# A change to a kernel

A Trainium2 kernel in Tile. Each change is traced through the code before it is run; then its result is given, and at the end why.

## The inputs

From the reference program:

~~~python
kernel_name = 'mk_recurrent_d1_jaxref_r4_987214'
_drawn_inputs = setup_inputs
def setup_inputs(seed: int=0):
    np.random.seed(seed)
    _w = jnp.asarray
    def _L0_attn_setup():
        import jax, jax.numpy as jnp
        import numpy as np
        import math
        FACTOR = 1
        key = jax.random.key(seed)
        x = jax.random.normal(key, (8, 128, 1024), dtype=jnp.float32)
        return {'x': x}
    _L0_attn_in = _L0_attn_setup()
    def _L0_ffn_setup():
        import jax, jax.numpy as jnp
        import numpy as np
        LORA_SCALING = 1.0 / 2.0
        def _qlora_linear(x, wq, A, B):
            w = jnp.tile(wq, (1, 4))
            base = x @ w.T
            lora = x @ A.T @ B.T
            return base + lora * LORA_SCALING
        key = jax.random.key(seed)
        ks = jax.random.split(key, 10)
        d, h, r = (1024, 2752, 2)
        return {'x': jax.random.normal(ks[0], (16, 1, d), dtype=jnp.float32), 'w1q': jax.random.normal(ks[1], (h, d // 4), dtype=jnp.float32) * 0.02, 'a1': jax.random.normal(ks[2], (r, d), dtype=jnp.float32) * 0.02, 'b1': jax.random.normal(ks[3], (h, r), dtype=jnp.float32) * 0.02, 'w3q': jax.random.normal(ks[4], (h, d // 4), dtype=jnp.float32) * 0.02, 'a3': jax.random.normal(ks[5], (r, d), dtype=jnp.float32) * 0.02, 'b3': jax.random.normal(ks[6], (h, r), dtype=jnp.float32) * 0.02, 'w2q': jax.random.normal(ks[7], (d, h // 4), dtype=jnp.float32) * 0.02, 'a2': jax.random.normal(ks[8], (r, h), dtype=jnp.float32) * 0.02, 'b2': jax.random.normal(ks[9], (d, r), dtype=jnp.float32) * 0.02}
    _L0_ffn_in = _L0_ffn_setup()
    _d = {'L0_attn_x': _L0_attn_in['x'], 'L0_ffn_w1q': _L0_ffn_in['w1q'], 'L0_ffn_a1': _L0_ffn_in['a1'], 'L0_ffn_b1': _L0_ffn_in['b1'], 'L0_ffn_w3q': _L0_ffn_in['w3q'], 'L0_ffn_a3': _L0_ffn_in['a3'], 'L0_ffn_b3': _L0_ffn_in['b3'], 'L0_ffn_w2q': _L0_ffn_in['w2q'], 'L0_ffn_a2': _L0_ffn_in['a2'], 'L0_ffn_b2': _L0_ffn_in['b2']}
    _x0 = _d['L0_attn_x']
    _d['L0_attn_x'] = jax.random.normal(jax.random.fold_in(jax.random.key(seed), 1), (2, 2048, 1024), dtype=_x0.dtype)
    del _x0
    return _d
def setup_inputs(seed=0):
    import zlib
    import numpy as np
    out = dict(_drawn_inputs(seed))
    spreads = {}
    factors = {'L0_ffn_a1': 8.0,
     'L0_ffn_b1': 8.0,
     'L0_ffn_a3': 8.0,
     'L0_ffn_b3': 8.0,
     'L0_ffn_a2': 8.0,
     'L0_ffn_b2': 8.0}
    for name, (base, spread) in spreads.items():
        noise = np.random.default_rng([zlib.crc32(name.encode()), seed]).standard_normal(out[name].shape)
        drawn = base * np.exp(spread * noise) if base else spread * noise
        out[name] = jnp.asarray(drawn.astype(out[name].dtype))
    for name, factor in factors.items():
        out[name] = (out[name] * factor).astype(out[name].dtype)
    return out
~~~

## The kernel

This version passes the check below.

~~~python
from contextlib import ExitStack
import concourse.bass as bass
import concourse.tile as tile
from concourse import mybir
from concourse._compat import with_exitstack
from concourse.masks import make_identity
F32 = mybir.dt.float32
U32 = mybir.dt.uint32
I32 = mybir.dt.int32
AF = mybir.ActivationFunctionType
ALU = mybir.AluOpType
L = 1024
H = 2752
Q1 = L // 4
Q2 = H // 4
TOP = 6
EPS = 1e-5
P = 128
RT = 4
NR = RT * P
NC = 6
NL = 129
FULL = 5
REST = Q2 - FULL * P
QF = FULL * P
MID = 2 * FULL
STEPS = MID + 1 + RT
ROLLS = 5
LEAD = 4
@with_exitstack
def block_kernel(ctx: ExitStack, tc: tile.TileContext, x, w13t, w5t, w2t, a13, b13, a2t, tf, ti, pick, out):
    nc = tc.nc
    rows = x.shape[0]
    macros = rows // NR
    def pool(name, bufs, space=None):
        kw = {} if space is None else {"space": space}
        return ctx.enter_context(tc.tile_pool(name=name, bufs=bufs, **kw))
    const = pool("const", 1)
    p1 = pool("p1", 1)
    p2 = pool("p2", 2)
    p3 = pool("p3", 3)
    p5 = pool("p5", ROLLS)
    small = pool("small", 3)
    keep = pool("keep", 9)
    dram = pool("dram", 9, bass.MemoryType.DRAM)
    ps = pool("ps", 7, bass.MemoryType.PSUM)
    psu = pool("psu", 1, bass.MemoryType.PSUM)
    def bank(name):
        return ps.tile([P, 512], F32, tag="ps", name=name)
    ident = const.tile([P, P], F32)
    base = const.tile([P, 1], I32)
    basef = const.tile([P, 1], F32)
    mhalf = const.tile([P, 1], F32)
    tf_sb = const.tile([P, 8, P], F32)
    ti_sb = const.tile([P, 6, NL], F32)
    w13_sb = const.tile([P, FULL, 4, 2, 2, P], F32)
    w5_sb = const.tile([P, 2, 4, P], F32)
    w2_sb = const.tile([P, NC, L], F32)
    b13_sb = const.tile([P, 2 * FULL + 1, P], F32)
    a2_sb = const.tile([P, 4 * NC, 2], F32)
    a13_sb = const.tile([P, 8, 32], F32)
    pick_sb = const.tile([P, P], F32)
    b = const.tile([P, 513], F32, name="b")
    def constants():
        nc.gpsimd.memset(mhalf, -0.5)
        nc.gpsimd.memset(b[:, 512:513], 0.0)
        make_identity(nc, ident)
        nc.gpsimd.iota(base, pattern=[[0, 1]], base=0, channel_multiplier=2 * L)
    def fold_b(b, bcs):
        at = lambda first, par, n: bass.AP(b.tensor, b.offset + first, [list(b.ap[0]), [par, 2], [n, P]])
        nc.gpsimd.tensor_tensor(bcs[:, 0:2, :], at(0, 1, 2), at(512, -1, -2), ALU.subtract)
        nc.gpsimd.tensor_tensor(bcs[:, 2:4, :], at(2, -1, 2), at(510, 1, -2), ALU.add)
    def fold_a(a, yc):
        half = lambda lo: a[:, lo : lo + 256].rearrange("p (n o) -> p o n", o=2)
        nc.vector.tensor_tensor(yc[:, 0:2, :], half(0), half(256), ALU.add)
        nc.vector.tensor_tensor(yc[:, 2:4, :], half(0), half(256), ALU.subtract)
    def fold_lora(nat):
        pairs = p1.tile([P, 2, 8, 4], F32, tag="e2", name="a_pairs")
        nc.gpsimd.tensor_tensor(pairs, nat[:, 0], nat[:, 1], ALU.add)
        nc.gpsimd.memset(a13_sb, 0.0)
        whole = p1.tile([P, 8, 4], F32, tag="o2", name="a_whole")
        nc.gpsimd.tensor_tensor(whole[:, :2], pairs[:, 0, :2], pairs[:, 1, :2], ALU.add)
        nc.gpsimd.tensor_tensor(whole[:, 2:], pairs[:, 0, 2:], pairs[:, 1, 2:], ALU.subtract)
        nc.scalar.activation(a13_sb[:, :, :4], whole, AF.Copy, scale=0.125)
    class Corr:
        def __init__(self, m):
            self.m, self.x, self.scratch, self.parts, self.lag, self.w = m, {}, {}, {}, {}, None
        def load(self, r, pool=None, tag="x"):
            row = (self.m * RT + r) * P
            self.x[r] = (pool or p3).tile([P, L], F32, tag=tag, name=f"x_{self.m}_{r}")
            nc.sync.dma_start(self.x[r], x[row : row + P, :])
        def stats(self, r):
            n, xt = f"{self.m}_{r}", self.x[r]
            stats = small.tile([P, 2, 6], F32, tag="stats", name=f"stats_{n}")
            for h in range(2):
                nc.vector.bn_stats(stats[:, h, :], xt[:, h * 512 : (h + 1) * 512])
            mv = small.tile([P, 2], F32, tag="mv", name=f"mv_{n}")
            nc.vector.bn_aggr(mv, stats)
            var = small.tile([P, 1], F32, tag="var", name=f"var_{n}")
            nc.vector.tensor_scalar(var, mv[:, 1:2], EPS, None, ALU.add)
            rstd = small.tile([P, 1], F32, tag="rstd", name=f"rstd_{n}")
            nc.gpsimd.tensor_tensor(rstd, var, mhalf, ALU.pow)
            self.parts[r] = (mv, rstd)
        def norm(self, r, tags=("yc", "bcs")):
            n, xt = f"{self.m}_{r}", self.x[r]
            mv, rstd = self.parts[r]
            nc.vector.tensor_scalar(xt, xt, mv[:, 0:1], rstd, ALU.subtract, ALU.mult)
            a = p1.tile([P, 512], F32, tag="a", name=f"a_{n}")
            yc = p1.tile([P, 4, P], F32, tag=tags[0], name=f"yc_{n}")
            bcs = p1.tile([P, 4, P], F32, tag=tags[1], name=f"bcs_{n}")
            nc.vector.tensor_tensor(a, xt[:, :512], xt[:, 512:], ALU.add)
            fold_a(a, yc)
            nc.gpsimd.tensor_tensor(b[:, :512], xt[:, :512], xt[:, 512:], ALU.subtract)
            fold_b(b[:, :], bcs)
            self.parts[r] = (yc, bcs)
        def save(self, r):
            scr = dram.tile([P, 2 * L], F32, tag="scr", name=f"scr_{self.m}_{r}")
            xt = self.x.pop(r)
            nc.sync.dma_start(scr[:, :L], xt)
            nc.sync.dma_start(scr[:, L:], xt)
            self.scratch[r] = scr
        def turn(self, r):
            m = self.m
            if r == 0:
                self.yT = p2.tile([P, 2, NR], F32, tag="yT", name=f"yT_{m}")
                self.cT = p1.tile([P, 2, NR], F32, tag="cT", name=f"cT_{m}")
                self.bT = p1.tile([P, 4, NR], F32, tag="bT", name=f"bT_{m}")
            cols = slice(r * P, (r + 1) * P)
            for i, src in enumerate(self.parts.pop(r)):
                t = bank(f"t{i}_{m}_{r}")
                for k in range(4):
                    nc.tensor.transpose(t[:, k * P : (k + 1) * P], src[:, k, :], ident)
                t3 = t.rearrange("p (k n) -> p k n", k=4)
                if i == 0:
                    nc.scalar.copy(self.yT[:, :, cols], t3[:, 0:2, :])
                    nc.scalar.copy(self.cT[:, :, cols], t3[:, 2:4, :])
                else:
                    nc.scalar.copy(self.bT[:, :, cols], t3)
        def lora_sum(self):
            acc = bank(f"ua_{self.m}")
            src = [self.yT[:, k, :] for k in range(2)] + [self.cT[:, k, :] for k in range(2)]
            src += [self.bT[:, k, :] for k in range(4)]
            for half in range(2):
                for g in range(4):
                    k = 4 * half + g
                    nc.tensor.matmul(
                        acc[32 * g : 32 * g + 32, :], lhsT=a13_sb[:, k, :], rhs=src[k], start=(half == 0), stop=(half == 1)
                    )
            self.some = p1.tile([P, NR], F32, tag="us", name=f"us_{self.m}")
            nc.scalar.copy(self.some, acc)
        def lora_spread(self):
            acc = bank(f"u_{self.m}")
            nc.tensor.matmul(acc, lhsT=pick_sb, rhs=self.some, start=True, stop=True)
            self.u = p2.tile([P, NR], F32, tag="u", name=f"u_{self.m}")
            nc.scalar.copy(self.u, acc)
        def power(self, g):
            m = self.m
            src = (self.yT, self.cT, self.bT[:, 0:2, :], self.bT[:, 2:4, :])[g]
            e, o = bank(f"fe_{m}_{g}"), bank(f"fo_{m}_{g}")
            nc.tensor.matmul(e, lhsT=tf_sb[:, 2 * g, :], rhs=src[:, 0, :], start=True, stop=True)
            nc.tensor.matmul(o, lhsT=tf_sb[:, 2 * g + 1, :], rhs=src[:, 1, :], start=True, stop=True)
            if g == 0:
                self.pwy = p1.tile([P, 2, NR], F32, tag="pwy", name=f"pwy_{m}")
                to = self.pwy
            else:
                to = src
            ec = p1.tile([P, NR], F32, tag="ec", name=f"ec_{m}_{g}")
            e2 = p1.tile([P, NR], F32, tag="e2", name=f"e2_{m}_{g}")
            o2 = p1.tile([P, NR], F32, tag="o2", name=f"o2_{m}_{g}")
            nc.scalar.copy(ec, e)
            nc.scalar.activation(e2, e, AF.Square)
            nc.scalar.activation(o2, o, AF.Square)
            nc.vector.tensor_tensor(to[:, 1, :], ec, o, ALU.mult)
            nc.gpsimd.tensor_tensor(to[:, 0, :], e2, o2, ALU.add)
            if g == 3:
                nc.gpsimd.tensor_tensor(self.bT[:, 0:2, :], self.bT[:, 0:2, :], to, ALU.add)
        def lags(self, r):
            n = f"{self.m}_{r}"
            cols = slice(r * P, (r + 1) * P)
            pw = [t[:, k, cols] for t in (self.pwy, self.cT, self.bT) for k in range(2)]
            even, odd = bank(f"e_{n}"), bank(f"o_{n}")
            for acc, parts in ((odd, (2,)), (even, (0, 1))):
                for par in range(2):
                    for g in parts:
                        k = 2 * g + 1 - par
                        nc.tensor.matmul(
                            acc[:, par * NL : (par + 1) * NL], lhsT=pw[k], rhs=ti_sb[:, k, :],
                            start=(g == parts[0]), stop=(g == parts[-1]),
                        )
            oc = p1.tile([P, 2 * NL], F32, tag="oc", name=f"oc_{n}")
            nc.scalar.copy(oc, odd[:, : 2 * NL])
            corr = p1.tile([P, L], F32, tag="corr", name=f"corr_{n}")
            lag_at = lambda first, par, step, count: bass.AP(
                corr.tensor, corr.offset + first, [list(corr.ap[0]), [par, 2], [step, count]]
            )
            by_par = lambda t, count: t.rearrange("p (o n) -> p o n", o=2)[:, :, :count]
            nc.vector.tensor_tensor(
                lag_at(1, -1, 2, P), by_par(even[:, : 2 * NL], P), by_par(oc, P), ALU.add
            )
            nc.vector.tensor_tensor(
                lag_at(511, 1, -2, P), by_par(even[:, : 2 * NL], P), by_par(oc, P), ALU.subtract
            )
            nc.vector.tensor_tensor(corr[:, 256:257], even[:, 2 * NL - 1 : 2 * NL], oc[:, 2 * NL - 1 : 2 * NL], ALU.add)
            nc.scalar.copy(corr[:, 513:], bass.AP(corr.tensor, corr.offset + 511, [list(corr.ap[0]), [-1, 511]]))
            return corr
        def search(self, r, corr):
            n = f"{self.m}_{r}"
            if r == 0:
                self.top = small.tile([P, RT, 8], F32, tag="top", name=f"top_{self.m}")
            nc.vector.max(self.top[:, r, :], corr)
            where = small.tile([P, 8], U32, tag="where", name=f"where_{n}")
            nc.vector.max_index(where, self.top[:, r, :], corr)
            lag = keep.tile([P, 8], U32, tag="lag", name=f"lag_{n}")
            nc.vector.tensor_scalar(lag, where, float(L - 1), basef, ALU.min, ALU.add)
            self.lag[r] = lag
        def weights(self):
            m, top = self.m, self.top
            e = small.tile([P, RT, TOP], F32, tag="e", name=f"e6_{m}")
            total = small.tile([P, RT], F32, tag="total", name=f"total_{m}")
            first = bass.AP(top.tensor, top.offset, [list(top.ap[0]), [8, RT], [0, TOP]])
            nc.vector.tensor_tensor(e, top[:, :, :TOP], first, ALU.subtract)
            nc.scalar.activation(e, e, AF.Exp)
            nc.vector.reduce_sum(total, e, mybir.AxisListType.X)
            nc.vector.reciprocal(total, total)
            self.w = small.tile([P, RT, TOP], F32, tag="w", name=f"w_{m}")
            each = bass.AP(total.tensor, total.offset, [list(total.ap[0]), [1, RT], [0, TOP]])
            nc.vector.tensor_tensor(self.w, e, each, ALU.mult)
    class Gathers:
        def __init__(self):
            self.ready, self.flying, self.s = [], [], {}
        def add(self, st, r):
            self.ready += [(st, r, k) for k in range(TOP)]
        def begin(self):
            while self.ready and len(self.flying) < LEAD:
                st, r, k = self.ready.pop(0)
                g = p5.tile([P, L], F32, tag="roll", name=f"roll_{st.m}_{r}_{k}")
                nc.gpsimd.indirect_dma_start(
                    out=g, out_offset=None, in_=st.scratch[r].rearrange("p (n o) -> (p n) o", o=1),
                    in_offset=bass.IndirectOffsetOnAxis(ap=st.lag[r][:, k : k + 1], axis=0),
                )
                self.flying.append((st, r, k, g))
        def sum(self, count):
            for _ in range(count):
                if not self.flying:
                    self.begin()
                st, r, k, g = self.flying.pop(0)
                w = st.w[:, r, k : k + 1]
                if k == 0:
                    s = self.s[st.m, r] = p3.tile([P, L], F32, tag="s", name=f"s_{st.m}_{r}")
                    nc.scalar.activation(s, g, AF.Copy, scale=w)
                else:
                    s = self.s[st.m, r]
                    nc.vector.scalar_tensor_tensor(s, g, w, s, ALU.mult, ALU.add)
    class Ffn:
        def __init__(self, m, st):
            self.m, self.st = m, st
            self.zf = [p1.tile([P, NR], F32, tag=f"zf{c}", name=f"zf_{m}_{c}") for c in range(NC)]
            self.u2 = psu.tile([P, NR], F32, tag="u2", name=f"u2_{m}")
            self.zs, self.late = {}, []
        def lora_mm(self, acc, at, q):
            nc.tensor.matmul(acc, lhsT=b13_sb[at, q, :], rhs=self.st.u[at, :], start=False, stop=True)
        def a2(self, c, zs, rows):
            for j, z in enumerate(zs):
                nc.tensor.matmul(
                    self.u2[32 * j : 32 * j + 2, :], lhsT=a2_sb[:rows, 4 * c + j, :], rhs=z[:rows, :],
                    start=(c == 0), stop=(c == FULL),
                )
        def flush(self):
            while self.late:
                self.late.pop(0)()
        def up(self, c, pair, mid):
            accs = []
            for jj in range(2):
                j = 2 * pair + jj
                for wi in range(2):
                    acc = bank(f"gu_{self.m}_{c}_{j}_{wi}")
                    for k in range(2):
                        nc.tensor.matmul(
                            acc, lhsT=w13_sb[:, c, j, wi, k, :], rhs=self.st.yT[:, k, :], start=(k == 0), stop=False
                        )
                    accs.append(acc)
                if jj == 0:
                    self.flush()
                    mid()
            for i, acc in enumerate(accs):
                self.lora_mm(acc, slice(32 * i, 32 * i + 4), 2 * c + pair)
            zs = self.zs.setdefault(c, [])
            for jj in range(2):
                z = p5.tile([P, NR], F32, tag="z", name=f"z_{self.m}_{c}_{2 * pair + jj}")
                nc.scalar.activation(z, accs[2 * jj], AF.Silu)
                nc.vector.tensor_tensor(z, z, accs[2 * jj + 1], ALU.mult)
                zs.append(z)
            zf = self.zf[c]
            if pair == 0:
                nc.gpsimd.tensor_tensor(zf, zs[0], zs[1], ALU.add)
            else:
                nc.gpsimd.tensor_tensor(zf, zf, zs[2], ALU.add)
                nc.gpsimd.tensor_tensor(zf, zf, zs[3], ALU.add)
                self.late.append(lambda: self.a2(c, zs, P))
        def up_rest(self, mid):
            accs = []
            for j in range(4):
                acc = bank(f"gu_{self.m}_{FULL}_{j}")
                for k in range(2):
                    nc.tensor.matmul(acc, lhsT=w5_sb[:, k, j, :], rhs=self.st.yT[:, k, :], start=(k == 0), stop=False)
                accs.append(acc)
                if j == 1:
                    self.flush()
                    mid()
            for j, acc in enumerate(accs):
                self.lora_mm(acc, slice(32 * j, 32 * j + 4), 2 * FULL)
            zs = self.zs[FULL] = []
            for j, acc in enumerate(accs):
                z = p5.tile([P, NR], F32, tag="z", name=f"z_{self.m}_{FULL}_{j}")
                nc.scalar.activation(z[:64, :], acc[:64, :], AF.Silu)
                nc.vector.tensor_tensor(z[:64, :], z[:64, :], acc[64:, :], ALU.mult)
                zs.append(z)
            self.late.append(lambda: self.a2(FULL, zs, 64))
            last = self.zf[FULL]
            nc.gpsimd.tensor_tensor(last[:64, :], zs[0][:64, :], zs[1][:64, :], ALU.add)
            nc.gpsimd.tensor_tensor(last[:64, :], last[:64, :], zs[2][:64, :], ALU.add)
            nc.vector.tensor_tensor(last[:64, :], last[:64, :], zs[3][:64, :], ALU.add)
        def lora_mid(self):
            self.flush()
            last = self.zf[FULL]
            for j in range(4):
                nc.vector.scalar_tensor_tensor(
                    last[0:2, :], self.u2[32 * j : 32 * j + 2, :], 0.5, last[0:2, :], ALU.mult, ALU.add
                )
            nc.scalar.copy(last[64:, :], last[:64, :])
        def down(self, r, mid):
            row = (self.m * RT + r) * P
            xs = []
            for d in range(2):
                xt = p2.tile([P, 512], F32, tag="x2", name=f"x2_{self.m}_{r}_{d}")
                nc.sync.dma_start(xt, x[row : row + P, d * 512 : (d + 1) * 512])
                xs.append(xt)
            accs = [bank(f"y_{self.m}_{r}_{d}") for d in range(2)]
            rc = slice(r * P, (r + 1) * P)
            for d, acc in enumerate(accs):
                for c in range(FULL):
                    nc.tensor.matmul(
                        acc, lhsT=self.zf[c][:, rc], rhs=w2_sb[:, c, d * 512 : (d + 1) * 512], start=(c == 0), stop=False
                    )
                if d == 0:
                    if r == 0:
                        self.lora_mid()
                    mid()
            for d, acc in enumerate(accs):
                at = slice(64 * d, 64 * d + 64)
                nc.tensor.matmul(
                    acc, lhsT=self.zf[FULL][at, rc], rhs=w2_sb[at, FULL, d * 512 : (d + 1) * 512], start=False, stop=True
                )
            return accs, xs
        def out(self, r, accs, xs, s):
            row = (self.m * RT + r) * P
            last = self.m == macros - 1 and r == RT - 1
            for d in range(2):
                cols = slice(d * 512, (d + 1) * 512)
                g = p2.tile([P, 512], F32, tag="g", name=f"g_{self.m}_{r}_{d}")
                nc.scalar.activation(g, accs[d], AF.Silu)
                nc.vector.tensor_tensor(g, s[:, cols], g, ALU.mult)
                (nc.vector if last else nc.gpsimd).tensor_tensor(g, g, xs[d], ALU.add)
                nc.sync.dma_start(out[row : row + P, cols], g)
    def plan(m, st, nxt, after, gathers):
        pre, mid, end = ([[] for _ in range(STEPS)] for _ in range(3))
        sums = [1] + [2] * 7 + [1] * 3 + [0, 3, 3, 0]
        first = m == 0
        if first:
            pre[1] += [lambda: st.power(0), lambda: st.power(1)]
            mid[1] += [lambda: st.power(2), lambda: st.power(3)]
            for r in range(RT):
                look(st, r, mid[2 + r], mid[2 + r], gathers)
            end[1 + RT].append(st.weights)
            sums = [0] * 6 + [3] * 6 + [3, 3, 0]
        if nxt is not None:
            if first:
                loads, stats, norms, turns = (2, 3, 4, 5), (3, 4, 5, 6), (4, 5, 6, 7), (6, 7, 8, 9)
                tags = (("yc", "bcs"), ("e2", "o2")) * 2
            else:
                loads, stats, norms, turns = (None, None, 1, 3), (None, 1, 3, 5), (0, 2, 4, 6), (2, 4, 6, 8)
                tags = (("yc", "bcs"),) * RT
            for r in range(RT):
                if loads[r] is not None:
                    pre[loads[r]].append(lambda r=r: nxt.load(r))
                if stats[r] is not None:
                    end[stats[r]].append(lambda r=r: nxt.stats(r))
                end[norms[r]].append(lambda r=r: (nxt.norm(r, tags[r]), nxt.save(r)))
                pre[turns[r]].append(lambda r=r: nxt.turn(r))
            mid[8 + first].append(nxt.lora_sum)
            (mid[9] if first else pre[9]).append(lambda: nxt.power(0))
            (pre[10] if first else mid[9]).extend([nxt.lora_spread, lambda: nxt.power(1)])
            (mid[10] if first else pre[10]).append(lambda: nxt.power(2))
            (pre[11] if first else mid[10]).append(lambda: nxt.power(3))
            for r in range(RT):
                look(nxt, r, mid[MID + 1 + r], end[MID + 1 + r], gathers)
            end[STEPS - 1].append(nxt.weights)
        if after is not None:
            pre[MID + 2].append(lambda: after.load(0))
            pre[MID + 4].append(lambda: after.load(1))
            end[MID + 4].append(lambda: after.stats(0))
        return pre, mid, end, sums
    def look(st, r, at, then, gathers):
        box = []
        at.append(lambda: box.append(st.lags(r)))
        then.append(lambda: (st.search(r, box.pop()), gathers.add(st, r)))
    with tc.manual_schedule():
        corrs = [Corr(m) for m in range(macros)] + [None, None]
        gathers = Gathers()
        st = corrs[0]
        st.load(0)
        nat = p1.tile([P, 2, 2, 8, 4], F32, tag="pwy", name="a_nat")
        nc.sync.dma_start(nat, a13)
        st.load(1)
        st.load(2)
        st.load(3, p3, "s")
        nc.sync.dma_start(pick_sb, pick)
        nc.sync.dma_start(w13_sb[:, 0], w13t[:, 0])
        nc.sync.dma_start(b13_sb, b13)
        nc.sync.dma_start(tf_sb, tf)
        nc.sync.dma_start(a2_sb, a2t)
        nc.sync.dma_start(w13_sb[:, 1], w13t[:, 1])
        nc.sync.dma_start(ti_sb, ti)
        for c in range(2, FULL):
            nc.sync.dma_start(w13_sb[:, c], w13t[:, c])
        constants()
        st.stats(0)
        st.stats(1)
        st.norm(0)
        st.stats(2)
        st.norm(1, ("zf0", "zf1"))
        st.turn(0)
        st.stats(3)
        fold_lora(nat)
        st.norm(2, ("zf2", "zf3"))
        st.turn(1)
        st.norm(3, ("zf4", "zf5"))
        st.turn(2)
        st.turn(3)
        nc.vector.tensor_copy(basef, base)
        for r in range(RT):
            st.save(r)
        nc.sync.dma_start(w5_sb, w5t)
        nc.sync.dma_start(w2_sb, w2t)
        st.lora_sum()
        for m in range(macros):
            ffn = Ffn(m, corrs[m])
            pre, mid, end, sums = plan(m, corrs[m], corrs[m + 1], corrs[m + 2], gathers)
            if m == 0:
                mid[0].append(st.lora_spread)
            for p in range(STEPS):
                for f in pre[p]:
                    f()
                gathers.begin()
                middle = lambda p=p: [f() for f in mid[p]]
                if p < MID:
                    ffn.up(p // 2, p % 2, middle)
                elif p == MID:
                    ffn.up_rest(middle)
                else:
                    r = p - MID - 1
                    accs, xs = ffn.down(r, middle)
                    ffn.out(r, accs, xs, gathers.s.pop((m, r)))
                gathers.sum(sums[p])
                for f in end[p]:
                    f()
def _tables():
    import numpy as np
    def wave(f, t):
        return np.exp(-2j * np.pi * (np.outer(t, f) % L) / L)
    n, j, k = np.arange(P), np.arange(64), np.arange(65)
    blocks = []
    for par in range(2):
        w = wave(4 * k, 2 * n + par)
        real = w.real.copy()
        if par:
            real[:, 64] = w.imag[:, 64]
        blocks.append(np.concatenate([real, w.imag[:, 1:64]], 1))
    for par in range(2):
        w = wave(4 * j + 2, 2 * n + par)
        blocks.append(np.concatenate([w.real, w.imag], 1))
    odd = 2 * n + 1
    blocks += [wave(odd, 2 * n + par).real for par in range(2)]
    last = wave(odd, 2 * n + 2).imag
    last[-1] *= 0.5
    blocks += [last, wave(odd, 2 * n + 1).imag]
    weight = np.full(65, 4.0)
    weight[[0, 64]] = 2.0
    fy, wy = np.concatenate([4 * k, 4 * k[1:64]]), np.concatenate([weight, weight[1:64]])
    dy = np.where(fy == 256, 0.0, np.where(fy == 0, 4.0, 8.0))
    fc = np.tile(4 * j + 2, 2)
    back = []
    for f, even, cross in ((fy, wy, dy), (fc, 4.0, 8.0), (odd, 4.0, 8.0)):
        for lags, scale in ((2 * np.arange(NL), even), (2 * np.arange(NL) + 1, cross)):
            back.append((scale / L * wave(f, lags).real).T)
    return np.stack(blocks, 1).astype(np.float32), np.ascontiguousarray(np.stack(back, 1).astype(np.float32))
def kernel(**inputs):
    import numpy as np
    import concourse.bacc as bacc
    from concourse.bass_utils import run_bass_kernel_spmd
    f32 = np.float32
    v = {k[3:] if k == "L0_attn_x" else k[7:]: np.asarray(a) for k, a in inputs.items()}
    xin = np.ascontiguousarray(inputs["L0_attn_x"])
    w13 = np.stack([v[k].reshape(4, Q2, P, 2)[:, :QF].reshape(4, FULL, P, P, 2) for k in ("w1q", "w3q")])
    w13 = np.ascontiguousarray(w13.transpose(4, 2, 1, 0, 5, 3))
    w5 = np.zeros((P, 2, 4, P), f32)
    for name, to in (("w1q", 2), ("w3q", 66)):
        w5[..., to : to + REST] = v[name].reshape(4, Q2, P, 2)[:, QF:].transpose(2, 3, 0, 1)
    w2t = np.zeros((P, NC, L), f32)
    w2t[:, :FULL] = v["w2q"].T[:QF].reshape(FULL, P, L).transpose(1, 0, 2)
    for to in (0, 64):
        w2t[to : to + 2, FULL] = v["b2"].T
        w2t[to + 2 : to + 2 + REST, FULL] = v["w2q"].T[QF:]
    a13 = np.zeros((P, 4, 8, 4), f32)
    both = np.concatenate([v["a1"], v["a3"]]).T
    n = np.arange(P)
    for par in range(2):
        k, at = 2 * n + par, (2 * n + 2, 2 * n + 1)[par]
        for part in (par, 2 + par):
            for i, t in enumerate((k, k + 256, k + 512, k + 768)):
                a13[:, 2 * (i % 2) + i // 2, part] = both[t]
        for i, t in enumerate((k, k + 512, -k, 512 - k)):
            a13[:, 2 * (i % 2) + i // 2, 4 + par] = both[t % L]
        for i, t in enumerate((at, at + 512, 512 - at, -at)):
            a13[:, 2 * (i % 2) + i // 2, 6 + par] = both[t % L]
    a13[-1, [1, 3], 6] = 0
    a13 = a13.reshape(P, 2, 2, 8, 4).transpose(0, 2, 1, 3, 4).copy()
    pick = np.zeros((P, P), f32)
    b13 = np.zeros((P, 2 * FULL + 1, P), f32)
    a2t = np.zeros((P, 4 * NC, 2), f32)
    b1, b3 = (v[k].T.reshape(2, 4, Q2) for k in ("b1", "b3"))
    for i in range(4):
        at = 32 * i
        for g in range(4):
            pick[32 * g + np.arange(4), 32 * i + np.arange(4)] = 1.0
        own, b = ((at, b1), (at + 2, b3))[i % 2]
        for q in range(2 * FULL):
            c, j = q // 2, 2 * (q % 2) + i // 2
            b13[own : own + 2, q] = b[:, j, c * P : (c + 1) * P]
        b13[at : at + 2, 2 * FULL, 2 : 2 + REST] = b1[:, i, QF:]
        b13[at + 2 : at + 4, 2 * FULL, 66 : 66 + REST] = b3[:, i, QF:]
    a2 = v["a2"].T.reshape(4, Q2, 2)
    for j in range(4):
        for c in range(FULL):
            a2t[:, 4 * c + j] = a2[j, c * P : (c + 1) * P]
        a2t[2 : 2 + REST, 4 * FULL + j] = a2[j, QF:]
    tf, ti = _tables()
    arrays = {
        "x": xin.reshape(-1, L), "w13t": w13, "w5t": w5, "w2t": w2t,
        "a13": a13, "b13": b13, "a2t": a2t, "tf": tf, "ti": ti, "pick": pick,
    }
    nc = bacc.Bacc("TRN2", target_bir_lowering=False, num_devices=1)
    args = [nc.dram_tensor(f"in_{k}", a.shape, F32, kind="ExternalInput").ap() for k, a in arrays.items()]
    args.append(nc.dram_tensor("out_0", arrays["x"].shape, F32, kind="ExternalOutput").ap())
    with tile.TileContext(nc) as tc:
        block_kernel(tc, *args)
    r = run_bass_kernel_spmd(nc, [{f"in_{k}": a for k, a in arrays.items()}], core_ids=[0])
    return r.results[0]["out_0"].reshape(xin.shape)
~~~

## The check

Each version is built for the chip and then run in the instruction-level simulator with its race detector on. The run must end, and the outputs must be finite and agree with the reference within bounds. A version can fail by a data race, a semaphore race, a deadlock, NaN or inf, wrong values, a read of memory that it has not written, or a refusal by the build. The simulator fills memory that was never written with NaN and refuses most reads of bytes that still belong to an earlier tile. Tile gives a tile its slot at its first write; tiles of one tag take their slots in the order in which the code first writes them, while other ready work may be reordered; a deadlock over slots is found when the kernel is built.

## Change 1, to the kernel above

~~~diff
--- before.py
+++ after.py
@@ -28,7 +28,7 @@
 ROLLS = 5
 LEAD = 4
 @with_exitstack
-def block_kernel(ctx: ExitStack, tc: tile.TileContext, x, w13t, w5t, w2t, a13, b13, a2t, tf, ti, pick, out):
+def block_kernel(ctx: ExitStack, tc: tile.TileContext, x, w13t, w0t, w5t, w2t, a13, b13, b5, a2t, tf, ti, pick, out):
     nc = tc.nc
     rows = x.shape[0]
     macros = rows // NR
@@ -43,26 +43,33 @@
     small = pool("small", 3)
     keep = pool("keep", 9)
     dram = pool("dram", 9, bass.MemoryType.DRAM)
-    ps = pool("ps", 7, bass.MemoryType.PSUM)
+    ps = pool("ps", 2, bass.MemoryType.PSUM)
+    psf = pool("psf", 5, bass.MemoryType.PSUM)
     psu = pool("psu", 1, bass.MemoryType.PSUM)
     def bank(name):
         return ps.tile([P, 512], F32, tag="ps", name=name)
+    def full(name):
+        return psf.tile([P, 512], F32, tag="psf", name=name)
     ident = const.tile([P, P], F32)
     base = const.tile([P, 1], I32)
     basef = const.tile([P, 1], F32)
     mhalf = const.tile([P, 1], F32)
     tf_sb = const.tile([P, 8, P], F32)
     ti_sb = const.tile([P, 6, NL], F32)
-    w13_sb = const.tile([P, FULL, 4, 2, 2, P], F32)
+    w13_sb = const.tile([P, FULL, 8, 2, P], F32)
     w5_sb = const.tile([P, 2, 4, P], F32)
     w2_sb = const.tile([P, NC, L], F32)
-    b13_sb = const.tile([P, 2 * FULL + 1, P], F32)
+    b5_sb = const.tile([P, P], F32)
+    b13_sb = const.tile([P, FULL, 8], F32)
     a2_sb = const.tile([P, 4 * NC, 2], F32)
     a13_sb = const.tile([P, 8, 32], F32)
     pick_sb = const.tile([P, P], F32)
+    minus = const.tile([P, 1], F32)
     b = const.tile([P, 513], F32, name="b")
     def constants():
         nc.gpsimd.memset(mhalf, -0.5)
+        nc.gpsimd.memset(minus, -1.0)
+        nc.gpsimd.memset(minus[0:1, :], 0.0)
         nc.gpsimd.memset(b[:, 512:513], 0.0)
         make_identity(nc, ident)
         nc.gpsimd.iota(base, pattern=[[0, 1]], base=0, channel_multiplier=2 * L)
@@ -70,9 +77,12 @@
         at = lambda first, par, n: bass.AP(b.tensor, b.offset + first, [list(b.ap[0]), [par, 2], [n, P]])
         nc.gpsimd.tensor_tensor(bcs[:, 0:2, :], at(0, 1, 2), at(512, -1, -2), ALU.subtract)
         nc.gpsimd.tensor_tensor(bcs[:, 2:4, :], at(2, -1, 2), at(510, 1, -2), ALU.add)
-    def fold_a(a, yc):
+    def lessen(w, w0):
+        nc.vector.scalar_tensor_tensor(w(0), w0, minus, w(0), ALU.mult, ALU.add)
+        nc.gpsimd.tensor_tensor(w(1), w(1), w0, ALU.subtract)
+    def fold_a(a, yc, rest):
         half = lambda lo: a[:, lo : lo + 256].rearrange("p (n o) -> p o n", o=2)
-        nc.vector.tensor_tensor(yc[:, 0:2, :], half(0), half(256), ALU.add)
+        nc.vector.scalar_tensor_tensor(yc[:, 0:2, :], half(0), rest, half(256), ALU.subtract, ALU.add)
         nc.vector.tensor_tensor(yc[:, 2:4, :], half(0), half(256), ALU.subtract)
     def fold_lora(nat):
         pairs = p1.tile([P, 2, 8, 4], F32, tag="e2", name="a_pairs")
@@ -100,16 +110,20 @@
             nc.vector.tensor_scalar(var, mv[:, 1:2], EPS, None, ALU.add)
             rstd = small.tile([P, 1], F32, tag="rstd", name=f"rstd_{n}")
             nc.gpsimd.tensor_tensor(rstd, var, mhalf, ALU.pow)
-            self.parts[r] = (mv, rstd)
+            shift = small.tile([P, 1], F32, tag="shift", name=f"shift_{n}")
+            nc.gpsimd.tensor_scalar(shift, mv[:, 0:1], rstd, -1.0, ALU.mult, ALU.mult)
+            self.parts[r] = (shift, rstd)
         def norm(self, r, tags=("yc", "bcs")):
             n, xt = f"{self.m}_{r}", self.x[r]
-            mv, rstd = self.parts[r]
-            nc.vector.tensor_scalar(xt, xt, mv[:, 0:1], rstd, ALU.subtract, ALU.mult)
+            shift, rstd = self.parts[r]
+            rest = small.tile([P, 1], F32, tag="rest", name=f"rest_{n}")
+            nc.scalar.activation(xt, xt, AF.Identity, bias=shift, scale=rstd, accum_out=rest)
+            nc.gpsimd.tensor_scalar(rest, rest, 1.0 / Q1, None, ALU.mult)
             a = p1.tile([P, 512], F32, tag="a", name=f"a_{n}")
             yc = p1.tile([P, 4, P], F32, tag=tags[0], name=f"yc_{n}")
             bcs = p1.tile([P, 4, P], F32, tag=tags[1], name=f"bcs_{n}")
             nc.vector.tensor_tensor(a, xt[:, :512], xt[:, 512:], ALU.add)
-            fold_a(a, yc)
+            fold_a(a, yc, rest)
             nc.gpsimd.tensor_tensor(b[:, :512], xt[:, :512], xt[:, 512:], ALU.subtract)
             fold_b(b[:, :], bcs)
             self.parts[r] = (yc, bcs)
@@ -151,9 +165,21 @@
         def lora_spread(self):
             acc = bank(f"u_{self.m}")
             nc.tensor.matmul(acc, lhsT=pick_sb, rhs=self.some, start=True, stop=True)
-            self.u = p2.tile([P, NR], F32, tag="u", name=f"u_{self.m}")
+            self.u = p1.tile([P, NR], F32, tag="u", name=f"u_{self.m}")
             nc.scalar.copy(self.u, acc)
-        def power(self, g):
+        def lora_rows(self):
+            rows = dram.tile([4, NR], F32, tag="rows", name=f"rows_{self.m}")
+            nc.sync.dma_start(rows, self.u[0:4, :])
+            self.yU = p1.tile([P, NR], F32, tag="yU", name=f"yU_{self.m}")
+            nc.sync.dma_start(self.yU[1:, :], self.yT[1:, 0, :])
+            nc.sync.dma_start(self.yU[0:1, :], self.u[2:3, :])
+            nc.sync.dma_start(self.yT[0:1, 0, :], self.u[0:1, :])
+            self.second = p1.tile([P, 2, NR], F32, tag="second", name=f"second_{self.m}")
+            for i in range(2):
+                nc.sync.dma_start(
+                    self.second[:, i, :], bass.AP(rows.tensor, rows.offset + (2 * i + 1) * NR, [[0, P], [1, NR]])
+                )
+        def power(self, g, bank=bank):
             m = self.m
             src = (self.yT, self.cT, self.bT[:, 0:2, :], self.bT[:, 2:4, :])[g]
             e, o = bank(f"fe_{m}_{g}"), bank(f"fo_{m}_{g}")
@@ -254,11 +280,19 @@
     class Ffn:
         def __init__(self, m, st):
             self.m, self.st = m, st
-            self.zf = [p1.tile([P, NR], F32, tag=f"zf{c}", name=f"zf_{m}_{c}") for c in range(NC)]
-            self.u2 = psu.tile([P, NR], F32, tag="u2", name=f"u2_{m}")
-            self.zs, self.late = {}, []
-        def lora_mm(self, acc, at, q):
-            nc.tensor.matmul(acc, lhsT=b13_sb[at, q, :], rhs=self.st.u[at, :], start=False, stop=True)
+            self.zs, self.late, self.accs = {}, [], {}
+        def start(self):
+            self.zf = [p1.tile([P, NR], F32, tag=f"zf{c}", name=f"zf_{self.m}_{c}") for c in range(NC)]
+            self.u2 = psu.tile([P, NR], F32, tag="u2", name=f"u2_{self.m}")
+        def seed(self, i, which=(0, 1)):
+            if i >= 4 * FULL:
+                return
+            c, j = divmod(i, 4)
+            for wi in which:
+                acc = full(f"gu_{self.m}_{c}_{j}_{wi}")
+                q = 2 * j + wi
+                nc.scalar.activation(acc, self.st.second[:, wi, :], AF.Copy, scale=b13_sb[:, c, q : q + 1])
+                self.accs.setdefault(i, []).append(acc)
         def a2(self, c, zs, rows):
             for j, z in enumerate(zs):
                 nc.tensor.matmul(
@@ -268,47 +302,47 @@
         def flush(self):
             while self.late:
                 self.late.pop(0)()
-        def up(self, c, pair, mid):
-            accs = []
+        def up(self, c, pair, mid, half):
+            zs, zf, st = self.zs.setdefault(c, []), self.zf[c], self.st
             for jj in range(2):
                 j = 2 * pair + jj
-                for wi in range(2):
-                    acc = bank(f"gu_{self.m}_{c}_{j}_{wi}")
+                accs = self.accs.pop(4 * c + j)
+                for wi, acc in enumerate(accs):
                     for k in range(2):
+                        y = (st.yT[:, 0, :], st.yU)[wi] if k == 0 else st.yT[:, 1, :]
                         nc.tensor.matmul(
-                            acc, lhsT=w13_sb[:, c, j, wi, k, :], rhs=self.st.yT[:, k, :], start=(k == 0), stop=False
+                            acc, lhsT=w13_sb[:, c, 2 * j + wi, k, :], rhs=y, start=False, stop=(k == 1),
+                            skip_group_check=True,
                         )
-                    accs.append(acc)
+                z = p5.tile([P, NR], F32, tag="z", name=f"z_{self.m}_{c}_{j}")
+                nc.scalar.activation(z, accs[0], AF.Silu)
+                self.seed(4 * c + j + 2)
+                nc.vector.tensor_tensor(z, z, accs[1], ALU.mult)
+                zs.append(z)
+                if j == 1:
+                    nc.gpsimd.tensor_tensor(zf, zs[0], zs[1], ALU.add)
+                elif j > 1:
+                    nc.gpsimd.tensor_tensor(zf, zf, z, ALU.add)
                 if jj == 0:
                     self.flush()
                     mid()
-            for i, acc in enumerate(accs):
-                self.lora_mm(acc, slice(32 * i, 32 * i + 4), 2 * c + pair)
-            zs = self.zs.setdefault(c, [])
-            for jj in range(2):
-                z = p5.tile([P, NR], F32, tag="z", name=f"z_{self.m}_{c}_{2 * pair + jj}")
-                nc.scalar.activation(z, accs[2 * jj], AF.Silu)
-                nc.vector.tensor_tensor(z, z, accs[2 * jj + 1], ALU.mult)
-                zs.append(z)
-            zf = self.zf[c]
-            if pair == 0:
-                nc.gpsimd.tensor_tensor(zf, zs[0], zs[1], ALU.add)
-            else:
-                nc.gpsimd.tensor_tensor(zf, zf, zs[2], ALU.add)
-                nc.gpsimd.tensor_tensor(zf, zf, zs[3], ALU.add)
+                    half()
+            if pair == 1:
                 self.late.append(lambda: self.a2(c, zs, P))
-        def up_rest(self, mid):
+        def up_rest(self, mid, half):
             accs = []
             for j in range(4):
-                acc = bank(f"gu_{self.m}_{FULL}_{j}")
+                acc = full(f"gu_{self.m}_{FULL}_{j}")
                 for k in range(2):
                     nc.tensor.matmul(acc, lhsT=w5_sb[:, k, j, :], rhs=self.st.yT[:, k, :], start=(k == 0), stop=False)
                 accs.append(acc)
                 if j == 1:
                     self.flush()
                     mid()
+                    half()
             for j, acc in enumerate(accs):
-                self.lora_mm(acc, slice(32 * j, 32 * j + 4), 2 * FULL)
+                at = slice(32 * j, 32 * j + 4)
+                nc.tensor.matmul(acc, lhsT=b5_sb[at, :], rhs=self.st.u[at, :], start=False, stop=True)
             zs = self.zs[FULL] = []
             for j, acc in enumerate(accs):
                 z = p5.tile([P, NR], F32, tag="z", name=f"z_{self.m}_{FULL}_{j}")
@@ -328,14 +362,14 @@
                     last[0:2, :], self.u2[32 * j : 32 * j + 2, :], 0.5, last[0:2, :], ALU.mult, ALU.add
                 )
             nc.scalar.copy(last[64:, :], last[:64, :])
-        def down(self, r, mid):
+        def down(self, r, mid, half):
             row = (self.m * RT + r) * P
             xs = []
             for d in range(2):
                 xt = p2.tile([P, 512], F32, tag="x2", name=f"x2_{self.m}_{r}_{d}")
                 nc.sync.dma_start(xt, x[row : row + P, d * 512 : (d + 1) * 512])
                 xs.append(xt)
-            accs = [bank(f"y_{self.m}_{r}_{d}") for d in range(2)]
+            accs = [full(f"y_{self.m}_{r}_{d}") for d in range(2)]
             rc = slice(r * P, (r + 1) * P)
             for d, acc in enumerate(accs):
                 for c in range(FULL):
@@ -346,6 +380,7 @@
                     if r == 0:
                         self.lora_mid()
                     mid()
+                    half()
             for d, acc in enumerate(accs):
                 at = slice(64 * d, 64 * d + 64)
                 nc.tensor.matmul(
@@ -362,20 +397,27 @@
                 nc.vector.tensor_tensor(g, s[:, cols], g, ALU.mult)
                 (nc.vector if last else nc.gpsimd).tensor_tensor(g, g, xs[d], ALU.add)
                 nc.sync.dma_start(out[row : row + P, cols], g)
-    def plan(m, st, nxt, after, gathers):
-        pre, mid, end = ([[] for _ in range(STEPS)] for _ in range(3))
-        sums = [1] + [2] * 7 + [1] * 3 + [0, 3, 3, 0]
+    def plan(m, st, nxt, after, gathers, ffn_next):
+        pre, mid, half, end = ([[] for _ in range(STEPS)] for _ in range(4))
         first = m == 0
+        sums = [(1, 0)] * 7 + [(1, 2)] * 3 + [(1, 1), (0, 0), (2, 1), (2, 1), (0, 0)]
+        sums[8] = (2, 2)
+        sums[10] = (0, 0)
+        sums[9] = (2, 2)
         if first:
-            pre[1] += [lambda: st.power(0), lambda: st.power(1)]
-            mid[1] += [lambda: st.power(2), lambda: st.power(3)]
             for r in range(RT):
-                look(st, r, mid[2 + r], mid[2 + r], gathers)
-            end[1 + RT].append(st.weights)
-            sums = [0] * 6 + [3] * 6 + [3, 3, 0]
+                look(st, r, mid[1 + r], end[1 + r], gathers)
+            end[RT].append(st.weights)
+            sums = [(0, 0)] * 5 + [(1, 0)] * 2 + [(1, 1)] + [(2, 2)] * 2 + [(2, 1), (2, 1), (2, 1), (2, 1), (0, 0)]
+            for c in range(1, FULL):
+                if c > 1:
+                    pre[c - 2].append(lambda c=c: load_first(c))
+                end[c - 1].append(lambda c=c: lessen_part(c))
+            pre[FULL - 2].append(lambda: load_first(FULL))
+            end[FULL - 1].append(lambda: lessen_part(FULL))
         if nxt is not None:
             if first:
-                loads, stats, norms, turns = (2, 3, 4, 5), (3, 4, 5, 6), (4, 5, 6, 7), (6, 7, 8, 9)
+                loads, stats, norms, turns = (1, 2, 4, 5), (3, 4, 5, 6), (4, 5, 6, 7), (6, 7, 8, 9)
                 tags = (("yc", "bcs"), ("e2", "o2")) * 2
             else:
                 loads, stats, norms, turns = (None, None, 1, 3), (None, 1, 3, 5), (0, 2, 4, 6), (2, 4, 6, 8)
@@ -389,23 +431,44 @@
                 pre[turns[r]].append(lambda r=r: nxt.turn(r))
             mid[8 + first].append(nxt.lora_sum)
             (mid[9] if first else pre[9]).append(lambda: nxt.power(0))
-            (pre[10] if first else mid[9]).extend([nxt.lora_spread, lambda: nxt.power(1)])
+            (pre[10] if first else mid[9]).append(lambda: nxt.power(1))
             (mid[10] if first else pre[10]).append(lambda: nxt.power(2))
             (pre[11] if first else mid[10]).append(lambda: nxt.power(3))
+            (mid[11] if first else pre[11]).extend([nxt.lora_spread, nxt.lora_rows])
+            if first:
+                ats, thens = (mid[12], pre[13], mid[13], mid[14]), (end[12], half[13], end[13], end[14])
+            else:
+                ats, thens = mid[MID + 1 :], end[MID + 1 :]
             for r in range(RT):
-                look(nxt, r, mid[MID + 1 + r], end[MID + 1 + r], gathers)
+                look(nxt, r, ats[r], thens[r], gathers)
             end[STEPS - 1].append(nxt.weights)
+            mid[STEPS - 1].append(lambda: (ffn_next.seed(0), ffn_next.seed(1, (0,))))
+            end[STEPS - 1].insert(0, lambda: ffn_next.seed(1, (1,)))
         if after is not None:
             pre[MID + 2].append(lambda: after.load(0))
             pre[MID + 4].append(lambda: after.load(1))
             end[MID + 4].append(lambda: after.stats(0))
-        return pre, mid, end, sums
+        return pre, mid, half, end, sums
     def look(st, r, at, then, gathers):
         box = []
         at.append(lambda: box.append(st.lags(r)))
         then.append(lambda: (st.search(r, box.pop()), gathers.add(st, r)))
+    first_times = {}
+    def load_first(c):
+        w0 = first_times[c] = p3.tile([P, 8, P], F32, tag="s", name=f"w0_{c}")
+        if c < FULL:
+            nc.sync.dma_start(w0, bass.AP(w0t.tensor, w0t.offset + c * 8 * P, [[0, P], [P, 8], [1, P]]))
+        else:
+            nc.sync.dma_start(w0[:, :4, :], bass.AP(w0t.tensor, w0t.offset + c * 8 * P, [[0, P], [P, 4], [1, P]]))
+    def lessen_part(c):
+        w0 = first_times.pop(c)
+        if c < FULL:
+            lessen(lambda k: w13_sb[:, c, :, k, :], w0)
+        else:
+            lessen(lambda k: w5_sb[:, k, :, :], w0[:, :4, :])
     with tc.manual_schedule():
         corrs = [Corr(m) for m in range(macros)] + [None, None]
+        ffns = [Ffn(m, corrs[m]) for m in range(macros)] + [None]
         gathers = Gathers()
         st = corrs[0]
         st.load(0)
@@ -415,14 +478,15 @@
         st.load(2)
         st.load(3, p3, "s")
         nc.sync.dma_start(pick_sb, pick)
+        nc.sync.dma_start(tf_sb, tf)
         nc.sync.dma_start(w13_sb[:, 0], w13t[:, 0])
+        load_first(0)
         nc.sync.dma_start(b13_sb, b13)
-        nc.sync.dma_start(tf_sb, tf)
+        nc.sync.dma_start(w13_sb[:, 1], w13t[:, 1])
+        load_first(1)
+        nc.sync.dma_start(ti_sb, ti)
         nc.sync.dma_start(a2_sb, a2t)
-        nc.sync.dma_start(w13_sb[:, 1], w13t[:, 1])
-        nc.sync.dma_start(ti_sb, ti)
-        for c in range(2, FULL):
-            nc.sync.dma_start(w13_sb[:, c], w13t[:, c])
+        nc.sync.dma_start(b5_sb, b5)
         constants()
         st.stats(0)
         st.stats(1)
@@ -438,30 +502,43 @@
         st.turn(2)
         st.turn(3)
         nc.vector.tensor_copy(basef, base)
+        lessen_part(0)
+        st.lora_sum()
+        st.power(0, full)
+        st.lora_spread()
+        st.lora_rows()
+        for g in range(1, 4):
+            st.power(g, full)
         for r in range(RT):
             st.save(r)
+        for c in range(2, FULL):
+            nc.sync.dma_start(w13_sb[:, c], w13t[:, c])
         nc.sync.dma_start(w5_sb, w5t)
         nc.sync.dma_start(w2_sb, w2t)
-        st.lora_sum()
+        ffns[0].seed(0)
+        ffns[0].seed(1)
         for m in range(macros):
-            ffn = Ffn(m, corrs[m])
-            pre, mid, end, sums = plan(m, corrs[m], corrs[m + 1], corrs[m + 2], gathers)
-            if m == 0:
-                mid[0].append(st.lora_spread)
+            ffn = ffns[m]
+            ffn.start()
+            pre, mid, half, end, sums = plan(m, corrs[m], corrs[m + 1], corrs[m + 2], gathers, ffns[m + 1])
             for p in range(STEPS):
                 for f in pre[p]:
                     f()
                 gathers.begin()
                 middle = lambda p=p: [f() for f in mid[p]]
+                def others(p=p):
+                    gathers.sum(sums[p][0])
+                    for f in half[p]:
+                        f()
                 if p < MID:
-                    ffn.up(p // 2, p % 2, middle)
+                    ffn.up(p // 2, p % 2, middle, others)
                 elif p == MID:
-                    ffn.up_rest(middle)
+                    ffn.up_rest(middle, others)
                 else:
                     r = p - MID - 1
-                    accs, xs = ffn.down(r, middle)
+                    accs, xs = ffn.down(r, middle, others)
                     ffn.out(r, accs, xs, gathers.s.pop((m, r)))
-                gathers.sum(sums[p])
+                gathers.sum(sums[p][1])
                 for f in end[p]:
                     f()
 def _tables():
@@ -502,10 +579,18 @@
     v = {k[3:] if k == "L0_attn_x" else k[7:]: np.asarray(a) for k, a in inputs.items()}
     xin = np.ascontiguousarray(inputs["L0_attn_x"])
     w13 = np.stack([v[k].reshape(4, Q2, P, 2)[:, :QF].reshape(4, FULL, P, P, 2) for k in ("w1q", "w3q")])
-    w13 = np.ascontiguousarray(w13.transpose(4, 2, 1, 0, 5, 3))
+    w13 = np.ascontiguousarray(w13.transpose(4, 2, 1, 0, 5, 3)).reshape(P, FULL, 8, 2, P)
+    w0 = np.zeros((FULL + 1, 8, P), f32)
+    w0[:FULL] = w13[0, :, :, 0]
+    b = np.stack([v[k].reshape(4, Q2, 2)[:, :QF].reshape(4, FULL, P, 2) for k in ("b1", "b3")])
+    b = b.transpose(4, 2, 1, 0, 3).reshape(2, FULL, 8, P)
+    w13[0, :, :, 0] = b[0]
+    b13 = np.ascontiguousarray(b[1].transpose(2, 0, 1))
     w5 = np.zeros((P, 2, 4, P), f32)
     for name, to in (("w1q", 2), ("w3q", 66)):
         w5[..., to : to + REST] = v[name].reshape(4, Q2, P, 2)[:, QF:].transpose(2, 3, 0, 1)
+    w0[FULL, :4] = w5[0, 0]
+    w5[0, 0] = 0
     w2t = np.zeros((P, NC, L), f32)
     w2t[:, :FULL] = v["w2q"].T[:QF].reshape(FULL, P, L).transpose(1, 0, 2)
     for to in (0, 64):
@@ -526,19 +611,15 @@
     a13[-1, [1, 3], 6] = 0
     a13 = a13.reshape(P, 2, 2, 8, 4).transpose(0, 2, 1, 3, 4).copy()
     pick = np.zeros((P, P), f32)
-    b13 = np.zeros((P, 2 * FULL + 1, P), f32)
+    b5 = np.zeros((P, P), f32)
     a2t = np.zeros((P, 4 * NC, 2), f32)
     b1, b3 = (v[k].T.reshape(2, 4, Q2) for k in ("b1", "b3"))
     for i in range(4):
         at = 32 * i
         for g in range(4):
             pick[32 * g + np.arange(4), 32 * i + np.arange(4)] = 1.0
-        own, b = ((at, b1), (at + 2, b3))[i % 2]
-        for q in range(2 * FULL):
-            c, j = q // 2, 2 * (q % 2) + i // 2
-            b13[own : own + 2, q] = b[:, j, c * P : (c + 1) * P]
-        b13[at : at + 2, 2 * FULL, 2 : 2 + REST] = b1[:, i, QF:]
-        b13[at + 2 : at + 4, 2 * FULL, 66 : 66 + REST] = b3[:, i, QF:]
+        b5[at : at + 2, 2 : 2 + REST] = b1[:, i, QF:]
+        b5[at + 2 : at + 4, 66 : 66 + REST] = b3[:, i, QF:]
     a2 = v["a2"].T.reshape(4, Q2, 2)
     for j in range(4):
         for c in range(FULL):
@@ -546,8 +627,8 @@
         a2t[2 : 2 + REST, 4 * FULL + j] = a2[j, QF:]
     tf, ti = _tables()
     arrays = {
-        "x": xin.reshape(-1, L), "w13t": w13, "w5t": w5, "w2t": w2t,
-        "a13": a13, "b13": b13, "a2t": a2t, "tf": tf, "ti": ti, "pick": pick,
+        "x": xin.reshape(-1, L), "w13t": w13, "w0t": w0, "w5t": w5, "w2t": w2t,
+        "a13": a13, "b13": b13, "b5": b5, "a2t": a2t, "tf": tf, "ti": ti, "pick": pick,
     }
     nc = bacc.Bacc("TRN2", target_bir_lowering=False, num_devices=1)
     args = [nc.dram_tensor(f"in_{k}", a.shape, F32, kind="ExternalInput").ap() for k, a in arrays.items()]
~~~

### Trace

1. Hunks in order.
- Signature: inputs `w0t`, `b5` added.
- PSUM: `ps` 7 to 2 banks, new `psf` with 5, `psu` 1.
- Constants: `w13_sb` regrouped, `b13_sb` shrunk, `b5_sb` and `minus` new.
- `lessen`, `fold_a` with `rest`; `stats` makes `shift`; `norm` moves to ScalarE with `accum_out`.
- `u` moves from p2 to p1; `lora_rows` writes `rows`, `yU`, row 0 of `yT`, and `second`.
- `Ffn`: `start`, `seed`, and `up` accumulating with `start=False`; `up_rest` and `down` use `full` and call `half`.
- `plan`: new `sums` pairs, moved looks, `load_first`/`lessen_part` on tag `s`.
- Prologue and host arrays reordered and rebuilt.

2. Space. PSUM is 2 + 5 + 1 = 8 banks, exactly all of them. In SBUF `b13_sb` drops from 11·128·4 = 5632 to 160 bytes, `b5_sb` adds 512, `u` drops 2048, `yU` adds 2048, `second` adds 4096. The net is below zero before a few [P,1] tiles, so no growth.

3. Algebra. The normalised row sums to nearly 0, and `rest` is that sum over 256, subtracted from each of 256 folded entries. Hence y_0 equals minus the sum of the others, and weights w_t − w_0 make entry 0 unnecessary. `lessen` multiplies `w0` by `minus`, which is −1 except 0 on partition 0, so the k=0 row of partition 0 keeps the host's `b[0]`. For k=1 every partition subtracts. In `w5` that row is 0. Both agree with t = 2n + par.

4. Host indices. `w13` transposed is (n, c, j, wi, par, out), reshaped to (P,5,8,2,P) with index 2j+wi. `b` transposed is (rank, c, j, wi, out), the same index. `w0[:FULL]` copies before `w13[0,:,:,0] = b[0]` overwrites. `b13` is (128,5,8), matching `b13_sb[:, c, q : q + 1]`. Consistent.

5. LoRA rows. For wi=0 row 0 of `yT` is `u[0]` and `second[:,0]` is row 1 of `rows`; for wi=1 `yU` row 0 is `u[2]` and `second[:,1]` is row 3. Is the original row 0 of `yT` still needed? `lora_sum` and `power(0)` read it; in the prologue both precede `lora_rows`, and later they run at steps 8 to 9 against step 11. Tile orders the overwrite after those reads.

6. Single-buffered lifetimes. Current `second` is last read by `seed(19)` at step 8 (i+2 with i=17), `yU` at step 9, `u` at step 10 in `up_rest`. The next macro writes `u` at pre[11] or mid[11], then the rest. All earlier readers have been written by then.

7. Seeded banks. Is a ScalarE seed kept by a matmul with `start=False`? The Trainium skill's PSUM page says engine writes leave the written-bits alone and such a matmul adds where the bit is set. `power(g, full)` makes eight `psf` tiles before the first seed, each [128,512] with `start=True`, setting every column. Eight tiles in turn cover five banks. Later users, `up_rest` and `down`, also write 128 partitions by 512 columns, so bits remain set. The dependence on turn-wise slot use is the only loose end.

8. `psf` slots in `up`. Tiles i=0 take 0,1; i=1 takes 2,3. In the first trip Silu frees slot 0, then `seed(2)` takes 4 and 0. At i=1, `seed(3)` takes 1 (freed by the multiply of i=0) and 2 (freed by the Silu just issued). i ≥ 20 returns. At step 14 first writes run y_3_0, three seeds, y_3_1: five banks, with step 13's released by `out`. The fourth seed is at end[14], after `out` has read both. No cycle.

9. `z`, bufs 5: four tiles of chunk c wait for `a2`; chunk c+1's first z takes the fifth, then `flush` releases four. It closes.

10. Tag `s`, 3 slots: x_0_3, w0_0, w0_1, then w0_2 at pre[0], w0_3 at pre[1] after `lessen_part(1)` at end[0], w0_4 at pre[2], w0_5 at pre[3], released at end[4]. The first `s_0_0` is at step 5. Weights for chunk c are lessened at end[c−1], used from step 2c; chunk 5 at end[4], used at 10.

11. Sums. First macro: 2 + 2 + 8 + 12 = 24. By the half of steps 11, 12, 13 and 14 the counts are 17, 20, 23 and 24, against 6, 12, 18 and 24 needed. Others: 7+3+4+4+0+0+3+3 = 24; 18 by step 11, 20 by step 12's half, 23 by 13's, 24 at 14. s_3 begins at step 12's half, after `out(0)`. Weights exist at end[4] before step 5. The two pops before and two after at steps 8 and 9 match LEAD 4.

12. Looks in the first macro. r=1 has `lags` in pre[13] and `search` in half[13]; r=2 has `lags` in mid[13]. `down` runs `mid()` before `half()`, so corr_1_2 is first written in the code before corr_1_1 is searched, and `corr` is p1 with one slot. Is it a deadlock? The write of corr_1_2 must await the release of corr_1_1, which needs `search(1)`. That search depends only on corr_1_1 and the small tiles, and nothing in it needs `lags(2)`. First writes of the tag stay in order, and ready work may be placed ahead of a blocked write, so the dependency graph has no cycle. Strict written order on VectorE would hang; what `manual_schedule` does with the blocked write is not printed.

13. `ps` with two banks: `power` and `lags` take two each and the copies or reads that free them follow in the same call; `turn`, `lora_sum`, `lora_spread` take one at a time.

14. Operands. The activation takes [P,1] bias and scale, and `rest` comes from the accumulator; `scalar_tensor_tensor` takes [P,1] scalars; GpSimd touches only SBUF. DMAs avoid PSUM. `rows` is written in full before its broadcast reads.

15. Forecast. Values, slots and bits follow through. The riskiest place is the `corr` order of step 12, closed by the freedom of the ready `search(1)` to go first; for data it is the seed, closed by the full-width matmuls of `power(g, full)`. A pass is expected, with deadlock as the main alternative.

Verdict before the run: it passes the check (chance of passing: 62 in 100).

### Result

The version deadlocked.

~~~text
DeadlockException: Deadlock detected!
Tile corr_1_2_1274 (needed by I-1275, InstTensorTensor from kernel.py::223) is waiting for a slot of tag 'corr' of pool 'p1' (bufs=1); all of that tag's slots are held by corr_1_1_1236.
Tile e_1_3_1334 (needed by I-1338, InstMatmult from kernel.py::212) is waiting for a slot of tag 'ps' of pool 'ps' (bufs=2); all of that tag's slots are held by e_1_2_1264, o_1_3_1335.
If the tiles on a line above must be live at the same time, raise bufs= for their tag or give some of them another tag.
  line 636, in kernel: with tile.TileContext(nc) as tc:
~~~

## Trying a fix

Step 12 found it: `corr_1_2` waits in `lags(2)` for `corr_1_1`, whose `search(1)` stands later, in `half[13]`; the `ps` line, with `e_1_2` held, follows from that. `lags(2)` must come after `search(1)`; moving it into `half[13]` leaves `search(1)` where the change put it.

~~~diff
--- before.py
+++ after.py
@@ -437,5 +437,5 @@
             (mid[11] if first else pre[11]).extend([nxt.lora_spread, nxt.lora_rows])
             if first:
-                ats, thens = (mid[12], pre[13], mid[13], mid[14]), (end[12], half[13], end[13], end[14])
+                ats, thens = (mid[12], pre[13], half[13], mid[14]), (end[12], half[13], end[13], end[14])
             else:
                 ats, thens = mid[MID + 1 :], end[MID + 1 :]
~~~

The loop over `r` fills `half[13]` with `search(1)` and then `lags(2)`, and `search(2)` stays in `end[13]`, so each `corr` tile is read out before the next is written. No slot count or space total changes. The other tags release in written order. The risk left is one the deadlock hid: a seeded bank that the matmuls of `power(g, full)` never covered. Chance of passing: 82 in 100.

The patched version passed the check.

The pass confirms that searching `corr_1_1` before `corr_1_2` is written cures the deadlock, and that no second fault lay behind it in the check; the patched version was not run on a chip. The patch gives up the placement of `lags(2)` ahead of the first two gather sums of step 13; it still stands ahead of the third. `mid[13]` for `search(1)` would be another place to mend. The bank coverage that the forecast feared gave no wrong values, but no run tested it alone.

## Why change 1 failed

With `bufs=1`, the last reader of one tile must be written before the first write of the next when both run on one engine whose written order is kept. The rule comes from the code, the message and the patched run. `search(1)` needs nothing that `lags(2)` writes, yet `corr_1_1` was never released, and the patch, which only writes `lags(2)` after `search(1)`, passed. So the builder did not move the ready reader ahead of the blocked write under `tc.manual_schedule()`. The first kernel was protected because its `look` lists put each search before the next `lags`.

On a chip. The build stops while the instructions are being ordered, so no program exists and nothing reaches a chip.

The trace in hindsight. Step 12 found the exact place and drew the wrong conclusion. It wrote that `search(1)` "depends only on corr_1_1 and the small tiles", which holds for its data but leaves out its place in VectorE's order, and step 15 closed on "the freedom of the ready `search(1)` to go first". That freedom was assumed: the check says only that other ready work may be reordered, and the kernel runs under `tc.manual_schedule()`. Step 12 had itself noted that strict VectorE order would hang.

Step 13 closed `ps` because the reads that free a bank follow in the same call. The reads of `even` are the `corr` writes themselves, so a blocked `corr` also pins a bank.

To carry over. When a change moves a producer or consumer between step lists, write out the resulting per-engine order for each tag whose slots can all be held at once, whatever its `bufs`. Under a manual schedule, do not close a slot cycle by supposing that a reader written later on the same engine will be moved ahead of the blocked write.
